# A change to a kernel

A Trainium2 kernel in raw Bass. Each change is traced through the code before it is run; then its result is given, and at the end why.

## The inputs

From the reference program:

~~~python
kernel_name = 'mk_seq_postln_d1_jaxref_r4_af8b33'
~~~

The reference program's inputs, by name, type and shape:

~~~text
L0_attn_x: float32 [8, 1024, 256]
L0_attn_Wq1: float32 [256, 256]
L0_attn_Wq2: float32 [256, 256]
L0_attn_Wk1: float32 [256, 256]
L0_attn_Wk2: float32 [256, 256]
L0_attn_Wv: float32 [512, 256]
L0_attn_Wc: float32 [256, 512]
L0_attn_gn_w: float32 [32]
L0_attn_gn_b: float32 [32]
L0_attn_gamma: float32 [32]
L0_attn_lq1: float32 [16, 1, 1]
L0_attn_lk1: float32 [16, 1, 1]
L0_attn_lq2: float32 [16, 1, 1]
L0_attn_lk2: float32 [16, 1, 1]
L0_ffn_wqkv: float32 [2, 256, 1536]
L0_ffn_q_scale: float32 [2, 64]
L0_ffn_k_scale: float32 [2, 64]
L0_ffn_wo: float32 [2, 512, 256]
L0_ffn_ln_g: float32 [2, 256]
L0_ffn_ln_b: float32 [2, 256]
L0_ffn_w1: float32 [2, 256, 1364]
L0_ffn_b1: float32 [2, 1364]
L0_ffn_w2: float32 [2, 682, 256]
L0_ffn_b2: float32 [2, 256]
~~~

## The kernel

This version passes the check below. Parts that the changes do not touch are left out, as marked.

~~~python
import math
from contextlib import ExitStack
import concourse.bass as bass
from concourse import mybir
F32 = mybir.dt.float32
BF16 = mybir.dt.bfloat16
ALU = mybir.AluOpType
ACT = mybir.ActivationFunctionType
AX_X = mybir.AxisListType.X
P = 128
EPS = 1e-5
NEG = -3.0e38
START = 64
HEADS = 16
HS = 16
VC = 2 * HS
LAMBDA_INIT = 0.8 - 0.6 * math.exp(-0.3 * (12 - 1))
SCALE = 1.0 / math.sqrt(HS)
Q_PARTS = (0, 0, 0, 1, 1, 2)
K_PARTS = (0, 1, 2, 0, 1, 0)
KDIM = HS * len(Q_PARTS)
KALL = KDIM + 2
UNROLL = 4
LAYERS = 2
LHEADS = 8
LD = 64
WIN = 8
HID = 682
HB = 6
HLAST = HID - (HB - 1) * P
HPAIR = 64 + HLAST
NORM_SHIFT = 10
def done(n):
# ... lines 34 to 54 stand in the diff
def slot_of(k):
    return k + (k >= T_AT)
def bank_of(slot):
    return 6 + slot % 2
QKV_SLOTS = 24
VGROUPS = 5
def EXTRA(g, e, nb):
    b, h = divmod(g, HEADS)
# ... lines 63 to 87 left out
def program(nc, d, nb):
    assert nb % 2 == 0
    with ExitStack() as ctx:
        top = [nc.sbuf_base]
        def sb(name, shape, dt):
            n = 2 if dt == BF16 else 4
            for x in shape[1:]:
                n *= x
            at = (top[0] + 31) // 32 * 32
            top[0] = at + n
            return nc.alloc_sbuf_tensor_at(name, shape, dt, offset=at)
        def sem(name):
            s = ctx.enter_context(nc.semaphore(name))
            counters.append(s)
            return s
        counters = []
        ps = ctx.enter_context(nc.psum_tensor("ps", [P, 8, 512], F32))
        psb = ps[:, :, :].bitcast(BF16)
        ones = sb("ones", [P, VC], F32)
        mean_w = sb("mean_w", [P, P], F32)
        eps_c = sb("eps_c", [P, 1], F32)
        identf = sb("identf", [P, P], F32)
# ... lines 110 to 144 stand in the diff
        mv = sb("mv", [P, 4, 2], F32)
        gl = sb("gl", [P, 4], F32)
        ga = sb("ga", [P, 4], F32)
# ... lines 148 to 156 stand in the diff
        tabs = [sb(f"tab{l}", [P, WIN, 4, LD], F32) for l in range(LAYERS)]
# ... lines 158 to 203 left out
        lam_ready = sem("lam_ready")
        proj_full = sem("proj_full")
        high_done = sem("high_done")
        rest_done = sem("rest_done")
        mid_done = sem("mid_done")
        low_done = sem("low_done")
        v_done = sem("v_done")
# ... lines 211 to 217 left out
        st_full = sem("st_full")
        exp_done = sem("exp_done")
# ... lines 220 to 225 stand in the diff
        wy_done = sem("wy_done")
        y_ready = [sem(f"y_ready{p}") for p in range(2)]
# ... lines 228 to 245 left out
        stored = [sem(f"stored{h}") for h in range(2)]
# ... lines 247 to 312 left out
        ALL = nb * HEADS
# ... lines 314 to 318 left out
        block = ctx.enter_context(nc.Block())
        @block.sync
        def _(sp):
# ... lines 322 to 327 left out
            def load_x(b):
                for half in range(2):
                    if b >= 2:
                        sp.wait_ge(z_done, done((b - 2) * 4 + 2 * half + 2))
                    cols = slice(half * 512, half * 512 + 512)
# ... lines 333 to 341 stand in the diff
                if g >= UNROLL:
                    sp.wait_ge(st_full, done((g - 3) * 16))
                for t, parts, n in ((qt, Q_PARTS, 0), (kt, K_PARTS, 2)):
                    sp.wait_ge(low_done, done(b * 16 + 8 * c + 4 + 2 * n))
                    for s in range(6):
                        sp.dma_start(t[HS * s:HS * (s + 1), u, :, :],
                                     part[p0:p0 + HS, parts[s], n:n + 2, c, :]).then_inc(op_ready[u], 16)
            def max_rows(g):
                slot = SLOTS - 1 if g == 0 else AHEAD + (g - 1) * SLOTS + (T_AT if g < ALL - 1 else 0)
                sp.wait_ge(max_free, done(slot + 1))
                for a in range(2):
                    sp.dma_start(qt[KDIM + a:KDIM + a + 1, g % UNROLL, :, :].rearrange("p i (k q) -> p (i k) q", q=P),
                                 mt[16 * a:16 * a + 16, :]).then_inc(mrow_ready, 16)
            def values_out(g):
                b, h = divmod(g, HEADS)
                sp.wait_ge(wy_done, done(g + 1))
                if h == 0 and b:
                    sp.wait_ge(out_full, done(b * 4))
# ... lines 360 to 367 stand in the diff
                sp.dma_start(tile[:], d[name][l].rearrange(f"p ({axes}) -> p {axes}", **sizes)).then_inc(signal, 16)
            def load(lb, half):
# ... lines 370 to 372 left out
                if lb >= nb:
                    sp.wait_ge(storedb[half], sent(lb - nb + 1))
                sp.dma_start(xs[:, :, 1 + half * 512:513 + half * 512],
                             d["sx"][lb, :, :, half * 512:half * 512 + 512].rearrange("c p t -> p c t")).then_inc(xs_ready[half], 16)
            def load_second_phase():
# ... lines 378 to 384 stand in the diff
                sp.dma_start(tabs[1][:], d["tabc"]).then_inc(tab_ready, 16)
# ... lines 386 to 391 left out
            for g in range(ALL):
# ... lines 393 to 405 left out
                if g == ALL - 3:
                    load_second_phase()
# ... lines 408 to 414 stand in the diff
                if n:
                    sp.wait_ge(storedf, sent(n))
                sp.dma_start(xf[:, :, :],
                             d["sx"][b, :, :, half * 512:half * 512 + 512].rearrange("c p t -> p c t")).then_inc(xf_ready, 16)
            def store_last(m):
                n = m - FIRST
                b, half = divmod(n, 2)
# ... lines 422 to 466 left out
        def _(pe):
# ... lines 468 to 470 left out
            def in_columns(bank, lo, hi, weights, moving, start, stop):
                for q in range(4):
                    mmi = pe.matmul(ps[32 * q:32 * q + 32, bank, lo:hi], weights[:, 32 * q:32 * q + 32], moving,
                                    start=start, stop=stop)
                return mmi
# ... lines 476 to 523 left out
            def extra(g, e, part_of):
                what, b, k = EXTRA(g, e, nb)
                bank = 2 * e
# ... lines 527 to 536 left out
            def extra_read(g, e):
# ... lines 538 to 540 left out
                if what == "v":
                    pe.wait_ge(v_done, done(b * 8 + k + 1))
# ... lines 543 to 547 left out
                    pe.wait_ge(lv_done, done(b * 2 + k + 1))
# ... lines 549 to 559 stand in the diff
                pe.wait_ge(max_free, done(slot - 1))
                pe.transpose(psb[0:32, bank_of(slot), 0:P], nm[:, :, :, :].rearrange("p a i k -> p (a i k)"),
                             ident_b[:]).then_inc(max_full, 1)
            def scores(g, kb, i):
                u = g % UNROLL
                if kb == 0:
                    if g:
                        extra_read(g - 1, i)
                    if i == 0:
# ... lines 569 to 594 stand in the diff
                piece(0, k, k)
# ... lines 596 to 607 left out
            for g in range(ALL):
                slot, two = AHEAD + g * SLOTS, g + 2 < ALL
                count = 0
                def pieces(n):
                    nonlocal count
                    if not two:
                        return
                    for k in range(count, count + n):
                        if k == T_AT:
                            max_transpose(g + 1, slot + k)
                        piece(g + 2, k, slot + slot_of(k))
                    count += n
                def next_scores(kb, i, then):
                    follow = (g, kb) if kb < 8 else (g + 1, 0)
# ... lines 622 to 667 stand in the diff
                b, oc, half = nb - 1, n % 2, n // 2
# ... lines 669 to 692 left out
            def project(W, n, bank, kc):
                w, l = W % WIN, W // (nb * WIN)
                at = w * P + 1 - kc
# ... lines 696 to 714 left out
            def values(W, kc):
                m, c = half_of(W), W % 4
                if kc == 0:
                    pe.wait_ge(vt_done, done(W))
                    if W == 0:
                        pe.wait_ge(max_free, done(SLOTS_ALL))
                    if W == 1:
                        pe.wait_ge(cen_done, done((nb - 1) * 2 + 1))
                    if W == 2:
                        pe.wait_ge(cen_done, done((nb - 1) * 2 + 2))
                    if W == 3:
                        pe.wait_ge(lv_done, done((nb - 1) * 2 + 2))
                    if m > 0 and c == 0:
                        pe.wait_ge(xo_done, done(2 * m - 1))
                    if m >= 0 and c == 1:
                        pe.wait_ge(fc_done, done(2 * m + 2))
                    if m >= 0 and c == 2:
                        pe.wait_ge(gv_done, done(m * HB + 5))
                    if m >= 0 and c == 3:
                        pe.wait_ge(hh_done, done(m * HB + 4))
                mmi = project(W, 2, fbank(m, V_USE[c]), kc)
                if kc == 1:
                    mmi.then_inc(v_full, 1)
# ... lines 738 to 754 left out
            def scores(W, hp):
                if W >= LAST:
                    return
# ... lines 758 to 764 stand in the diff
                for q in range(2):
                    rows = slice(64 * q, 64 * q + 64)
                    pe.matmul(ps[:, 4 + q, score_cols(hp, n)], qp[rows, hp, :],
                              kp[rows, hp, :, :].rearrange("p a k -> p (a k)")[:, 0:n], start=True, stop=True).then_inc(s_full, 1)
# ... lines 769 to 776 left out
            def weigh(W, hp):
                n = 1 if W % WIN == 0 else 2
                if hp == 0:
                    pe.wait_ge(vt_done, done(W + 1))
                    pe.wait_ge(o_read, done(W))
                    n_last = half_of(W) - 1 - FIRST
                    if n_last >= 0 and W % 4 == 1:
                        pe.wait_ge(lc_done, done(n_last + 1))
                    if n_last >= 0 and W % 4 == 2:
                        pe.wait_ge(ll_done, done(n_last + 1))
                pe.wait_ge(t_read, done(W * 6 + 3 + hp))
                for a in range(n):
                    for q in range(2):
                        mmi = pe.matmul(ps[64 * q:64 * q + 64, 6, hp * P:(hp + 1) * P],
                                        vt[:, a, (2 * hp + q) * LD:(2 * hp + q + 1) * LD],
                                        ptw[:, hp, 2 * q + a, :], start=a == 0, stop=a == n - 1)
                mmi.then_inc(o_full, 1)
# ... lines 794 to 890 left out
            def ffn_out(m, oc, js, beside):
# ... lines 892 to 898 left out
                for j in js:
                    rows = slice(0, P if j < HB - 1 else HLAST)
# ... lines 901 to 1062 left out
        def _(act):
            act.wait_ge(w_ready, sent(TENSORS_A))
            act.wait_ge(const_ready, done(8))
            act.wait_ge(lam_ready, done(1))
            act.activation(lam_t[:, :, :], lam_t[:, :, :], ACT.Exp, scale=-1.0).then_inc(lam_ready, 1)
            act.preload_act_table_set("natural_log_exp_and_others")
            def high(b, k, bank):
                c, n, half = k // 8, k % 8 // 2, k % 2
                if b and k % 8 == 0:
                    for u in range(UNROLL):
# ... lines 1073 to 1083 stand in the diff
                    act.wait_ge(pv_done, done(((group - VGROUPS) * 4 + 4) * 8))
                act.wait_ge(proj_full, done(b * QKV_SLOTS + 8 + n + 1))
                act.activation(va[:, group % VGROUPS, 4 * t:4 * t + 4, :],
                               ps[:, bank, :].rearrange("p (k e) -> p k e", e=P), ACT.Copy).then_inc(v_done, 1)
            def squares_z(b, half):
                act.wait_ge(cen_done, done(b * 2 + half + 1))
                act.wait_ge(var_full, done(b * 2 + half))
                act.wait_ge(low_done, done(min(b + 2, nb) * 16))
                act.activation(rest[:, :, :], z[:, :, half * 512:half * 512 + 512], ACT.Square).then_inc(sq_done, 1)
            def log_variance(b, half, bank):
                act.wait_ge(var_full, done(b * 2 + half + 1))
                act.wait_ge(norm_done, done(b * 2 + half - 1))
                act.activation(rla[:, half, :], ps[:, bank, :], ACT.Ln, bias=eps_c[:, 0:1]).then_inc(lv_done, 1)
# ... lines 1097 to 1123 stand in the diff
                act.activation(v, mv[:, J % 4:J % 4 + 1, 1], ACT.Ln, bias=eps_c[:, 0:1]).then_inc(gl_done, 1)
                act.wait_ge(gl_done, done(J + 1))
                act.activation(v, v, ACT.Exp, scale=-0.5).then_inc(gr_done, 1)
# ... lines 1127 to 1144 left out
            for s in range(QKV_SLOTS):
# ... lines 1146 to 1149 left out
                else:
                    k = s if s < 8 else s - 8
                    high(0, k, s % 4)
# ... lines 1153 to 1166 stand in the diff
                exps(g, 3)
                exps(g, 4)
                extra_first(g, 0)
                exps(g, 5)
# ... lines 1171 to 1180 stand in the diff
                    return
# ... lines 1182 to 1191 left out
            def values(W):
                act.wait_ge(v_full, done(W + 1))
                act.wait_ge(o_full, done(W * 4))
                act.activation(vt[:, W % 2, :], ps[:, fbank(half_of(W), V_USE[W % 4]), :], ACT.Copy).then_inc(vt_done, 1)
# ... lines 1196 to 1236 left out
            def scale_bias(m):
# ... lines 1238 to 1241 left out
                for kc in range(2):
                    act.activation(cn[:, kc, :], cn[:, kc, :], ACT.Identity,
                                   scale=lnp[:, 0, kc:kc + 1], bias=lnp[:, 1, kc:kc + 1]).then_inc(hn_done, 1)
# ... lines 1245 to 1391 left out
        def _(dve):
            dve.memset(mc[:, :, :, :], NEG).then_inc(const_ready, 1)
            dve.memset(kt[96:128, :, :, :], -1.0).then_inc(const_ready, 1)
            dve.wait_ge(w_ready, sent(TENSORS_A))
            dve.tensor_copy(ident_b[:], identf[:]).then_inc(ident_ready, 1)
            dve.tensor_tensor(lam_t[:, :, :], lam_in[:, 0:2, :], lam_in[:, 2:4, :], ALU.mult).then_inc(lam_ready, 1)
            dve.wait_ge(lam_ready, done(2))
            dve.tensor_scalar(lam_t[:, :, :], lam_t[:, :, :], 1.0, None, ALU.add).then_inc(lam_ready, 1)
            dve.wait_ge(lam_ready, done(3))
            dve.reciprocal(lam_t[:, :, :], lam_t[:, :, :]).then_inc(lam_ready, 1)
# ... lines 1402 to 1409 stand in the diff
            dve.wait_ge(lam_ready, done(8))
            dve.wait_ge(const_ready, done(8))
            def residual(b, k, bank):
                c, n, half = k // 8, k % 8 // 2, k % 2
                dve.wait_ge(high_done, done(b * 16 + k + 1))
                if b * 16 + k >= 2:
# ... lines 1416 to 1428 stand in the diff
                dve.wait_ge(mean_full, done(b * 2 + half + 1))
                dve.tensor_tensor(zh, zh, ps[:, bank, :].unsqueeze(1).broadcast_to([P, 2, 512]),
                                  ALU.subtract).then_inc(cen_done, 1)
            def divide_z(b, half):
                zh = z[:, :, half * 512:half * 512 + 512]
# ... lines 1434 to 1450 stand in the diff
                ins.then_inc(max_free, 1)
            def two_parts(g, slot):
                dve.wait_ge(max_free, done(slot + 1))
                dve.tensor_tensor(mm[:, :, :], mc[:, :, 0, :], mc[:, :, 1, :], ALU.max).then_inc(mx_done, 1)
# ... lines 1455 to 1457 left out
                dve.tensor_tensor(nm[:, 1, :, :], mm[:, :, :], nm[:, 0, :, :], ALU.subtract).then_inc(nm_done, 1)
            def copy_maxima(g, slot):
                dve.wait_ge(max_full, done(slot + 1))
                if g:
                    dve.wait_ge(mrow_ready, sent(2 * g))
# ... lines 1463 to 1474 stand in the diff
                dve.bn_stats(bs[:, J % 4, half, :], ya[:, J % 4, half * 512:half * 512 + 512]).then_inc(bn_done, 1)
            def statistics(J):
                dve.wait_ge(bn_done, done(2 * J + 2))
                dve.bn_aggr(mv[:, J % 4, :], bs[:, J % 4, :, :].rearrange("p a s -> p (a s)")).then_inc(bnag_done, 1)
            def over_time(J):
                j = J % 4
                of = slice(j, j + 1)
# ... lines 1482 to 1509 left out
            for g in range(ALL):
                b, h = divmod(g, HEADS)
                slot = AHEAD + g * SLOTS
# ... lines 1513 to 1562 left out
            def rotate_own(W):
# ... lines 1564 to 1566 left out
                src = ps[:, 0:2, :].rearrange("p a (h e) -> p a h e", e=LD)
# ... lines 1568 to 1572 left out
            def rotate_other(W):
# ... lines 1574 to 1576 left out
                src = ps[:, 0:2, :].rearrange("p a (h e) -> p a h e", e=LD)
# ... lines 1578 to 1614 left out
            def residual(m, oc):
# ... lines 1616 to 1620 left out
                at = slice(1 + m % 2 * 512, 513 + m % 2 * 512)
# ... lines 1622 to 1766 left out
            J = nb * 4 - 1
# ... lines 1768 to 1793 left out
        @block.gpsimd
        def _(pool):
            for s in counters:
                pool.sem_inc(s, START)
            pool.memset(ones[:], 1.0).then_inc(const_ready, 1)
            pool.memset(mean_w[:], 1.0 / 256).then_inc(const_ready, 1)
            pool.memset(eps_c[:], EPS).then_inc(const_ready, 1)
# ... lines 1801 to 1831 stand in the diff
                    for u in range(UNROLL):
                        pool.wait_ge(op_ready[u], sent(12 * ALL // UNROLL))
# ... lines 1834 to 1837 left out
                if 2 <= kb <= 3:
                    par = kb - 2
                    own = window[:, par, par * P:(par + 1) * P]
                    pool.affine_select(out=own, in_=own, compare_op=ALU.is_ge, fill=NEG, base=0,
                                       pattern=[[-1, P]], channel_multiplier=1)
                if 4 <= kb <= 5:
                    par = kb - 4
                    prev = window[:, par, (1 - par) * P:(2 - par) * P]
                    i = pool.affine_select(out=prev, in_=prev, compare_op=ALU.is_ge, fill=NEG, base=0,
# ... lines 1847 to 1860 stand in the diff
                        extra_low(g, kb - 6)
            def combine(W):
                pool.wait_ge(rn_done, done(W + 1))
                pool.wait_ge(rot_done, done(W))
                pool.tensor_tensor(nt[:, :], rn2[:, :], rn2[:, :], ALU.mult).then_inc(nt_done, 1)
                pool.wait_ge(nt_done, done(W * 4 + 1))
                pool.tensor_tensor(nt[:, :], nt[:, :], rn[:, :], ALU.mult).then_inc(nt_done, 1)
# ... lines 1868 to 1871 left out
            def sum_channels(m):
                at = 1 + m % 2 * 512
# ... lines 1874 to 1887 left out
            def final_sum_squares(m):
# ... lines 1889 to 1893 left out
                pool.tensor_tensor(bothf[:, 1, :], sqx[:, 0, :], sqx[:, 1, :], ALU.add).then_inc(lqc_sum, 1)
            combine(0)
            for W in range(LAST):
                m = half_of(W)
                if W + 1 < LAST:
# ... lines 1899 to 1905 stand in the diff
                    sum_channels(m)
# ... lines 1907 to 1916 left out
def rotary_tables(np):
    f = np.float32
    n = WIN * P
    half = np.arange(0, LD, 2, dtype=f)
# ... lines 1921 to 1923 left out
    base = (half + f(0.4 * LD)) / f(1.4 * LD)
# ... lines 1925 to 1927 left out
    rows = [np.concatenate([cos, cos], 1) * np.concatenate([decay, decay], 1) * f(8.0) * up,
# ... lines 1929 to 1931 left out
    tab = np.stack(rows, 1).astype(f)
    return tab.reshape(WIN, P, 4, LD).transpose(1, 0, 2, 3)
def layouts(inp):
    import numpy as np
# ... lines 1936 to 1942 stand in the diff
    out["wc"] = f["attn_Wc"].T.reshape(4, P, 256).transpose(1, 0, 2)
    out["gnp"] = np.stack([np.tile(f["attn_" + n], 4) for n in ("gn_w", "gn_b", "gamma")], 1)
    lam = np.stack([f["attn_" + n].reshape(HEADS) for n in ("lq1", "lq2", "lk1", "lk2")])
    out["lam"] = np.broadcast_to(lam, (P, 4, HEADS))
    out["identf"] = np.eye(P, dtype=np.float32)
    flat = lambda a: a.reshape(LAYERS, a.shape[1], -1)
    out["wqkv"] = flat(f["ffn_wqkv"].reshape(LAYERS, 2, P, 1536).transpose(0, 2, 1, 3))
# ... lines 1950 to 1976 left out
def kernel(**inputs):
# ... lines 1978 to 1983 left out
    nb = laid["x"].shape[0]
# ... lines 1985 to 1989 left out
    d["sx"] = nc.dram_tensor("between_phases", (nb * (LAYERS + 1), 2, P, 1024), _mybir.dt.float32, kind="Internal").ap()
# ... lines 1991 to 1994 left out
~~~

## The check

Each version is built for the chip and then run in the instruction-level simulator with its race detector on. The run must end, and the outputs must be finite and agree with the reference within bounds. A version can fail by a data race, a semaphore race, a deadlock, NaN or inf, wrong values, a read of memory that it has not written, or a refusal by the build. The simulator fills memory that was never written with NaN and refuses most reads of bytes that still belong to an earlier tile. The race detector takes semaphore waits and drains, with what follows from them, as order. Queue order serves between TensorE's matmuls and transposes, except in the row-tile case below; on another engine it does not order a compute instruction's write after an earlier compute instruction's read, whatever the distance. It also counts as data races, when nothing orders them, two engines on one PSUM bank and 32-partition quadrant, reads included; two matmuls from different row tiles of one tiling mode into one bank and quadrant; and two Pool instructions in which different Q7 cores both read or both write the same 16 partitions, the cores being counted from each operand's start partition. A wait on an engine's compute instruction covers its earlier compute instructions. Most reads of SBUF or PSUM bytes last written under another tensor's name are refused, padding included.

## Change 1, to the kernel above

~~~diff
--- before.py
+++ after.py
@@ -34,21 +34,35 @@
     return n + START
 def sent(n):
     return 16 * n + START
+LEFT_HALF = (0, 3, 4, 7)
+RIGHT_HALF = (6, 5, 2, 1)
+Q_ORDER = LEFT_HALF + RIGHT_HALF
+K_ORDER = RIGHT_HALF + LEFT_HALF
+def q_at(block):
+    return Q_ORDER.index(block) * P
+def k_at(block):
+    return K_ORDER.index(block) * P
+def widths(kb):
+    return tuple(P * sum(r >= kb for r in half) for half in (LEFT_HALF, RIGHT_HALF))
 def max_pieces():
     out = []
     for r in range(8):
-        for c0 in range(0, (r + 1) * P, 512):
-            c1 = min(c0 + 512, (r + 1) * P)
-            out.append((r, c0, c1 - c0, c1 == (r + 1) * P))
-    return out
-def halves(kb):
-    out = []
-    for half in range(2):
-        lo, hi = max(kb * P, half * 512), (half + 1) * 512
-        if lo < hi:
-            out.append((half, lo, hi))
+        places = [K_ORDER.index(block) for block in range(r + 1)]
+        lo, hi, own = min(places), max(places) + 1, K_ORDER.index(r)
+        cut = min(hi - lo, (r % 4 + 1))
+        if own == lo and r:
+            mask_at = 384
+            diag, other = (lo, lo + cut), (lo + cut, hi)
+        else:
+            mask_at = 512 - cut * P
+            diag, other = (hi - cut, hi), (lo, hi - cut)
+        if other[0] < other[1]:
+            out.append((r, other[0] * P, (other[1] - other[0]) * P, None))
+        out.append((r, diag[0] * P, cut * P, mask_at))
     return out
 PIECES = max_pieces()
+WHOLE_SUMS = 6
+ADD_PARTS = 8
 SLOTS = 2 * len(PIECES) + 1
 T_AT = 4
 AHEAD = 2 * SLOTS - 1
@@ -110,35 +124,33 @@
         base_ab = top[0]
         wqk = sb("wqk", [P, 2, 4, 2, P], F32)
         wv = sb("wv", [P, 2, 512], F32)
-        lam_in = sb("lam_in", [P, 4, HEADS], F32)
-        lam_t = sb("lam_t", [P, 2, HEADS], F32)
         part = sb("part", [P, 3, 4, 2, 1024], BF16)
         base_qk = top[0]
         qt = sb("qt", [P, UNROLL, 2, 1024], BF16)
         kt = sb("kt", [P, UNROLL, 2, 1024], BF16)
-        pt = sb("pt", [P, 2, 2, 1024], F32)
+        ptiles = [sb(f"pt{n}", [P, 2, w], F32) for n, w in enumerate((1024, 896, 768, 640))]
         base_late = top[0]
         ident_b = sb("ident_b", [P, P], BF16)
-        causal = sb("causal", [P, 512], BF16)
+        causal = sb("causal", [P, 768], BF16)
         wc = sb("wc", [P, 4, 256], F32)
         gnp = sb("gnp", [P, 3], F32)
         gsc = sb("gsc", [P, 2], F32)
-        nlam = sb("nlam", [P, HEADS, VC], F32)
+        nlam = sb("nlam", [P, HEADS], F32)
         xt = sb("xt", [P, 2, 2, 1024], F32)
         rest = sb("rest", [P, 2, 512], F32)
         va = sb("va", [P, VGROUPS, 8, P], F32)
         vs = sb("vs", [P, 2, 8, VC], F32)
-        pt6 = sb("pt6", [P, 2, 256], F32)
         z = sb("z", [P, 2, 1024], F32)
+        lam_in = z[:, 0, 0:4 * HEADS].rearrange("p (n h) -> p n h", h=HEADS)
+        lam_t = z[:, 0, 4 * HEADS:6 * HEADS].rearrange("p (n h) -> p n h", h=HEADS)
         rla = sb("rla", [P, 2, 512], F32)
         junk = sb("junk", [P, 2, 512], BF16)
         mc = sb("mc", [P, 2, 2, 8], F32)
         mm = sb("mm", [P, 2, 8], F32)
         nm = sb("nm", [P, 2, 2, 8], BF16)
         mt = sb("mt", [32, P], BF16)
-        ev = sb("ev", [P, 1024], F32)
-        wy = sb("wy", [P, 2, 1024], F32)
-        rb = wy[0:64, 0, :]
+        wy = sb("wy", [P, 2, 512], F32)
+        rb = sb("rb", [P, 512], F32)
         ya = sb("ya", [P, 4, 1024], F32)
         yb = sb("yb", [P, 1024], F32)
         bs = sb("bs", [P, 4, 2, 6], F32)
@@ -148,9 +160,10 @@
         gb = sb("gb", [P, 4], F32)
         assert top[0] <= nc.sbuf_top, top[0]
         def probs(kb):
-            return pt6 if kb == 6 else pt[:, kb % 2, :, :]
-        def first(kb):
-            return 6 * P if kb == 6 else 0
+            return ptiles[(0, 1, 2, 3, 1, 2, 3, 2)[kb]]
+        def part_cols(n, half):
+            at = 512 * (1 - half if n < 2 else half)
+            return slice(at, at + 512)
         top[0] = base_ab
         window = sb("window", [P, 2, 256], F32)
         wqkv0 = sb("wqkv0", [P, 2, 1536], F32)
@@ -220,6 +233,8 @@
         masked = sem("masked")
         vs_ready = sem("vs_ready")
         pv_done = sem("pv_done")
+        add_done = sem("add_done")
+        sums_done = sem("sums_done")
         ev_done = sem("ev_done")
         ln_done = sem("ln_done")
         rb_done = sem("rb_done")
@@ -333,9 +348,11 @@
                     sp.dma_start(xt[:, b % 2, :, cols], d["x"][b, :, :, cols].rearrange("c p t -> p c t")).then_inc(x_ready[b % 2 * 2 + half], 16)
             def store_x(b):
                 for half in range(2):
-                    cols = slice(half * 512, half * 512 + 512)
                     sp.wait_ge(norm_done, done(b * 2 + half + 1))
-                    sp.dma_start(d["sx"][b, :, :, cols].rearrange("c p t -> p c t"), z[:, :, cols]).then_inc(stored[half], 16)
+                    for n in range(4 * half, 4 * half + 4):
+                        block = K_ORDER[n]
+                        sp.dma_start(d["sx"][b, :, :, block * P:(block + 1) * P].rearrange("c p t -> p c t"),
+                                     z[:, :, n * P:(n + 1) * P]).then_inc(stored[half], 16)
             def operands(g):
                 b, h = divmod(g, HEADS)
                 u, c, p0 = h % UNROLL, h // 8, HS * (h % 8)
@@ -360,8 +377,10 @@
                 if h % 4 == 0 and g:
                     sp.wait_ge(ysum_done, done(g // 4))
                 rows = slice(VC * (h % 4), VC * (h % 4 + 1))
-                sp.dma_start(ya[rows, h // 4, :], wy[64:96, h % 2, :]).then_inc(y_ready[h % 2], 16)
-                sp.dma_start(yb[rows, :], wy[96:128, h % 2, :]).then_inc(y_ready[h % 2], 16)
+                for half in range(2):
+                    cols, at = slice(512 - 512 * half, 1024 - 512 * half), 64 * half
+                    sp.dma_start(ya[rows, h // 4, cols], wy[at:at + 32, h % 2, :]).then_inc(y_ready[h % 2], 16)
+                    sp.dma_start(yb[rows, cols], wy[at + 32:at + 64, h % 2, :]).then_inc(y_ready[h % 2], 16)
             def fill(tile, name, l, signal):
                 axes = " ".join("ijkm"[:len(tile.shape) - 1])
                 sizes = {x: n for x, n in zip("jkm", tile.shape[2:])}
@@ -378,7 +397,7 @@
                 for u in range(UNROLL):
                     sp.wait_ge(op_ready[u], sent(12 * ALL // UNROLL))
                 for half in range(2):
-                    sp.wait_ge(stored[half], sent(1))
+                    sp.wait_ge(stored[half], sent(4))
                 load(0, 0)
                 fill(wqkv[0], "wqkv", 0, wq_ready[0])
                 sp.dma_start(scl[:], d["scl"]).then_inc(tab_ready, 16)
@@ -408,7 +427,7 @@
             values_out(ALL - 1)
             store_x(nb - 1)
             for half in range(2):
-                sp.wait_ge(stored[half], sent(nb))
+                sp.wait_ge(stored[half], sent(4 * nb))
             def load_first(m):
                 n = m - FIRST
                 b, half = divmod(n, 2)
@@ -549,11 +568,12 @@
             def piece(g, k, slot):
                 r, c0, w, _ = PIECES[k % 12]
                 u, i = g % UNROLL, k // 12
+                at = q_at(r)
                 if k == 0:
                     pe.wait_ge(op_ready[u], sent((g - u) * 3 + 12))
                 if slot >= 2:
                     pe.wait_ge(max_free, done(slot - 1))
-                in_columns(bank_of(slot), 0, w, qt[0:KDIM, u, i, r * P:(r + 1) * P],
+                in_columns(bank_of(slot), 0, w, qt[0:KDIM, u, i, at:at + P],
                            kt[0:KDIM, u, i, c0:c0 + w], True, True).then_inc(max_full, 1)
             def max_transpose(g, slot):
                 pe.wait_ge(nm_done, done(g + 1))
@@ -569,26 +589,38 @@
                         pe.wait_ge(mrow_ready, sent(2 * g + 2))
                 if g or kb or i:
                     pe.wait_ge(exp_done, done(g * 16 + 2 * kb + i - 1))
-                for half, lo, hi in halves(kb):
-                    mmi = in_columns(2 * i + half, lo - half * 512, hi - half * 512,
-                                     kt[0:KALL, u, i, kb * P:(kb + 1) * P], qt[0:KALL, u, i, lo:hi], True, True)
-                mmi.then_inc(st_full, 1)
-            def values(g, kb, n):
-                half, lo, hi = halves(kb)[n]
-                if kb == 0 and g:
-                    pe.wait_ge(ev_done, done(g * 2 + (half - 1)))
-                if n == 0:
-                    if kb == 0:
-                        pe.wait_ge(vs_ready, done(g + 1))
-                    pe.wait_ge(masked, done(g * 8 + kb + 1))
+                left, right = widths(kb)
+                own = kt[0:KALL, u, i, k_at(kb):k_at(kb) + P]
+                if kb < 4:
+                    in_columns(2 * i, 512 - left, 512, own, qt[0:KALL, u, i, 512 - left:512], True, True)
+                    in_columns(2 * i + 1, 0, right, own, qt[0:KALL, u, i, 512:512 + right], True, True).then_inc(st_full, 1)
+                else:
+                    in_columns(2 * i + 1, 0, left + right, own, qt[0:KALL, u, i, 512 - left:512 + right],
+                               True, True).then_inc(st_full, 1)
+            def in_halves(bank, kb, weights):
+                left, right = widths(kb)
                 for q in range(4):
-                    i = q % 2
-                    v = va[:, (g // 4) % VGROUPS, kb, VC * (g % 4):VC * (g % 4 + 1)]
-                    w = (v, vs[:, g % 2, kb, :])[i] if q < 2 else ones[:]
-                    mmi = pe.matmul(ps[32 * q:32 * q + 32, 4 + half, lo - half * 512:hi - half * 512], w,
-                                    probs(kb)[:, i, lo - first(kb):hi - first(kb)], start=kb == 0, stop=kb == 4 * half + 3)
-                if n == len(halves(kb)) - 1:
-                    mmi.then_inc(pv_done, 1)
+                    i, half = q % 2, q // 2
+                    lo, hi = ((512 - left, 512), (0, right))[half]
+                    if lo < hi:
+                        mmi = pe.matmul(ps[32 * q:32 * q + 32, bank, lo:hi], weights[i],
+                                        probs(kb)[:, i, half * left:half * left + hi - lo],
+                                        start=kb == 0, stop=kb == 7 - half)
+                return mmi
+            def values(g, kb):
+                if kb == 0:
+                    if g:
+                        pe.wait_ge(ev_done, done(g))
+                    pe.wait_ge(vs_ready, done(g + 1))
+                pe.wait_ge(masked, done(g * 8 + kb + 1))
+                v = va[:, (g // 4) % VGROUPS, k_at(kb) // P, VC * (g % 4):VC * (g % 4 + 1)]
+                in_halves(4, kb, (v, vs[:, g % 2, k_at(kb) // P, :])).then_inc(pv_done, 1)
+            def sums(g, kb):
+                if kb == 0:
+                    if g:
+                        pe.wait_ge(ln_done, done(g))
+                    pe.wait_ge(add_done, done((g + 1) * ADD_PARTS))
+                in_halves(5, kb, (ones[:], ones[:])).then_inc(sums_done, 1)
             for s in range(16):
                 first_projection(s)
             for k in range(24):
@@ -622,46 +654,51 @@
                     if follow[0] < ALL:
                         scores(follow[0], follow[1], i)
                     pieces(then)
-                def weigh(kb, n, then):
-                    values(g, kb, n)
+                def weigh(kb, then):
+                    values(g, kb)
+                    pieces(then)
+                def total(kb, then):
+                    sums(g, kb)
                     pieces(then)
                 def unit(e, part_of, then):
                     extra(g, e, part_of)
                     pieces(then)
                 next_scores(1, 0, 1)
                 next_scores(1, 1, 1)
-                weigh(0, 0, 1)
+                weigh(0, 1)
                 next_scores(2, 0, 1)
-                weigh(0, 1, 1)
                 if g == ALL - 2:
                     max_transpose(g + 1, slot)
                 next_scores(2, 1, 1)
-                weigh(1, 0, 2)
-                weigh(1, 1, 0)
+                weigh(1, 2)
                 next_scores(3, 0, 1)
                 next_scores(3, 1, 1)
-                weigh(2, 0, 0)
-                weigh(2, 1, 1)
-                next_scores(4, 0, 0)
-                weigh(3, 0, 1)
-                weigh(3, 1, 1)
+                weigh(2, 1)
+                next_scores(4, 0, 1)
+                weigh(3, 1)
                 next_scores(4, 1, 1)
                 unit(0, 0, 0)
                 unit(0, 1, 1)
                 next_scores(5, 0, 1)
                 next_scores(5, 1, 0)
+                total(0, 0)
                 unit(1, 0, 1)
                 unit(1, 1, 0)
+                total(3, 1)
                 next_scores(6, 0, 0)
                 next_scores(6, 1, 1)
-                weigh(4, 0, 1)
-                weigh(5, 0, 0)
+                weigh(4, 0)
+                total(4, 1)
+                weigh(5, 0)
+                total(5, 1)
                 next_scores(7, 0, 0)
-                next_scores(7, 1, 2)
+                next_scores(7, 1, 1)
                 next_scores(8, 0, 1)
                 next_scores(8, 1, 1)
-                weigh(6, 0, 1)
-                weigh(7, 0, 0)
+                weigh(6, 0)
+                total(6, 1)
+                weigh(7, 0)
+                total(7, 0)
             pe.wait_ge(exp_done, done(ALL * 16))
             pe.wait_ge(k2_ready, done(3))
             def tail_out(n, f):
@@ -758,7 +795,8 @@
                 if hp == 0:
                     pe.wait_ge(t_read, done(W * 6 + 2))
                 if W == 0 and hp == 0:
-                    pe.wait_ge(ev_done, done(ALL * 2))
+                    pe.wait_ge(ev_done, done(ALL))
+                    pe.wait_ge(ln_done, done(ALL))
                 if hp % 2 == 0:
                     pe.wait_ge(s_read, done(W * 4 + hp))
                 n = P if W % WIN == 0 else 256
@@ -1073,11 +1111,11 @@
                         last = (b - 1) * HEADS + 8 * c + 4 + u
                         act.wait_ge(op_ready[u], sent((last - u) * 3 + 12))
                 act.wait_ge(proj_full, done(b * QKV_SLOTS + (k if k < 8 else k + 8) + 1))
-                act.activation(part[:, 0, n, c, half * 512:half * 512 + 512], ps[:, bank, :], ACT.Copy).then_inc(high_done, 1)
+                act.activation(part[:, 0, n, c, part_cols(n, half)], ps[:, bank, :], ACT.Copy).then_inc(high_done, 1)
             def middle(b, k):
                 c, n, half = k // 8, k % 8 // 2, k % 2
                 act.wait_ge(rest_done, done(b * 16 + k + 1))
-                act.activation(part[:, 1, n, c, half * 512:half * 512 + 512], rest[:, k % 2, :], ACT.Copy).then_inc(mid_done, 1)
+                act.activation(part[:, 1, n, c, part_cols(n, half)], rest[:, k % 2, :], ACT.Copy).then_inc(mid_done, 1)
             def keep_v(b, n, bank):
                 group, t = b * 4 + n // 2, n % 2
                 if t == 0 and group >= VGROUPS:
@@ -1097,27 +1135,51 @@
             def inverse_deviation_z(b, half):
                 act.wait_ge(lv_done, done(b * 2 + half + 1))
                 act.activation(rla[:, half, :], rla[:, half, :], ACT.Exp, scale=-0.5).then_inc(rs_done, 1)
+            def place_values(g):
+                b, h = divmod(g, HEADS)
+                v = va[:, (g // 4) % VGROUPS, :, VC * (h % 4):VC * (h % 4 + 1)]
+                act.wait_ge(v_done, done(b * 8 + h // 4 * 2 + 2))
+                if g >= 2:
+                    act.wait_ge(pv_done, done((g - 1) * 8))
+                act.activation(vs[:, g % 2, :, :], v, ACT.Copy, scale=nlam[:, h:h + 1]).then_inc(vs_ready, 1)
             def exps(g, kb):
+                if kb == 0 and g:
+                    act.wait_ge(sums_done, done((g - 1) * WHOLE_SUMS + 1))
+                if kb == 1 and g:
+                    act.wait_ge(sums_done, done((g - 1) * WHOLE_SUMS + 3))
+                if kb == 2 and g:
+                    act.wait_ge(sums_done, done(g * WHOLE_SUMS))
+                if kb == 3 and g:
+                    act.wait_ge(sums_done, done((g - 1) * WHOLE_SUMS + 5))
+                if kb == 4:
+                    act.wait_ge(pv_done, done(g * 8 + 2))
+                    act.wait_ge(add_done, done(g * ADD_PARTS + 4))
+                if kb == 5:
+                    act.wait_ge(pv_done, done(g * 8 + 3))
+                    act.wait_ge(add_done, done((g + 1) * ADD_PARTS))
+                if kb == 6:
+                    act.wait_ge(sums_done, done(g * WHOLE_SUMS + 2))
+                if kb == 7:
+                    act.wait_ge(sums_done, done(g * WHOLE_SUMS + 4))
+                left, right = widths(kb)
                 for i in range(2):
                     act.wait_ge(st_full, done(g * 16 + 2 * kb + i + 1))
-                    if i == 0 and kb == 0 and g:
-                        act.wait_ge(pv_done, done(g * 8 - 3))
-                    if i == 0 and kb and g * 8 + kb >= 2:
-                        act.wait_ge(pv_done, done(g * 8 + kb - 1))
-                    act.activation(probs(kb)[:, i, kb * P - first(kb):1024 - first(kb)],
-                                   ps[:, 2 * i:2 * i + 2, :].rearrange("p a q -> p (a q)")[:, kb * P:1024],
-                                   ACT.Exp, scale=SCALE).then_inc(exp_done, 1)
-            def copy_out(g, half):
-                act.wait_ge(pv_done, done(g * 8 + 4 * half + 4))
-                if half == 0:
-                    act.wait_ge(wy_done, done(g))
-                act.activation(ev[:, half * 512:half * 512 + 512], ps[:, 4 + half, :], ACT.Copy).then_inc(ev_done, 1)
+                    if kb < 4:
+                        src = ps[:, 2 * i:2 * i + 2, :].rearrange("p a q -> p (a q)")[:, 512 - left:512 + right]
+                    else:
+                        src = ps[:, 2 * i + 1, 0:left + right]
+                    act.activation(probs(kb)[:, i, 0:left + right], src, ACT.Exp, scale=SCALE).then_inc(exp_done, 1)
+            def copy_out(g):
+                act.wait_ge(pv_done, done(g * 8 + 8))
+                if g >= 2:
+                    act.wait_ge(y_ready[g % 2], sent(g // 2 * 4))
+                act.activation(wy[:, g % 2, :], ps[:, 4, :], ACT.Copy).then_inc(ev_done, 1)
+                act.wait_ge(sums_done, done((g + 1) * WHOLE_SUMS))
+                act.wait_ge(wy_done, done(g))
+                act.activation(rb[:, :], ps[:, 5, :], ACT.Ln).then_inc(ln_done, 1)
             def invert(g):
-                act.wait_ge(ev_done, done(g * 2 + 2))
-                act.wait_ge(wy_done, done(g))
-                act.activation(rb, ev[64:128, :], ACT.Ln).then_inc(ln_done, 1)
                 act.wait_ge(ln_done, done(g + 1))
-                act.activation(rb, rb, ACT.Exp, scale=-1.0).then_inc(rb_done, 1)
+                act.activation(rb[:, :], rb[:, :], ACT.Exp, scale=-1.0).then_inc(rb_done, 1)
             def over_time(J):
                 v = gl[:, J % 4:J % 4 + 1]
                 act.wait_ge(bnag_done, done(J + 1))
@@ -1153,14 +1215,18 @@
                     if k % 8:
                         middle(0, k - 1)
             middle(0, 15)
+            place_values(0)
             for g in range(ALL):
                 b, h = divmod(g, HEADS)
                 exps(g, 0)
                 if g:
-                    copy_out(g - 1, 1)
+                    copy_out(g - 1)
                 exps(g, 1)
                 if g:
                     invert(g - 1)
+                if g + 1 < ALL:
+                    place_values(g + 1)
+                if g:
                     if h % 4 == 1 and g > 4:
                         over_time(g // 4 - 1)
                 exps(g, 2)
@@ -1171,10 +1237,9 @@
                 extra_second(g, 0)
                 extra_first(g, 1)
                 exps(g, 6)
-                copy_out(g, 0)
                 exps(g, 7)
                 extra_second(g, 1)
-            copy_out(ALL - 1, 1)
+            copy_out(ALL - 1)
             invert(ALL - 1)
             def squares(W):
                 if W >= LAST:
@@ -1402,8 +1467,7 @@
             dve.wait_ge(lam_ready, done(4))
             dve.tensor_tensor(lam_t[:, 0, :], lam_t[:, 1, :], lam_t[:, 0, :], ALU.subtract).then_inc(lam_ready, 1)
             dve.wait_ge(lam_ready, done(5))
-            dve.tensor_scalar(nlam[:, :, :], lam_t[:, 0, :].unsqueeze(2).broadcast_to([P, HEADS, VC]),
-                              -LAMBDA_INIT, None, ALU.add).then_inc(lam_ready, 1)
+            dve.tensor_scalar(nlam[:, :], lam_t[:, 0, :], -LAMBDA_INIT, None, ALU.add).then_inc(lam_ready, 1)
             dve.tensor_tensor(gsc[:, :], gnp[:, 0:2], gnp[:, 2:3].broadcast_to([P, 2]), ALU.mult).then_inc(lam_ready, 1)
             dve.wait_ge(lam_ready, done(7))
             dve.tensor_scalar(gsc[:, :], gsc[:, :], 1.0 - LAMBDA_INIT, None, ALU.mult).then_inc(lam_ready, 1)
@@ -1416,13 +1480,13 @@
                     dve.wait_ge(low_done, done(b * 16 + k - 1))
                 if b >= 2 and k == 0:
                     dve.wait_ge(var_full, done((b - 2) * 2 + 2))
-                dve.tensor_tensor(rest[:, k % 2, :], ps[:, bank, :], part[:, 0, n, c, half * 512:half * 512 + 512],
+                dve.tensor_tensor(rest[:, k % 2, :], ps[:, bank, :], part[:, 0, n, c, part_cols(n, half)],
                                   ALU.subtract).then_inc(rest_done, 1)
             def add_x(b, n, bank):
                 oc, cols = n % 2, slice(n // 2 * 512, n // 2 * 512 + 512)
                 dve.wait_ge(out_full, done(b * 4 + n + 1))
                 if b:
-                    dve.wait_ge(stored[n // 2], sent(b))
+                    dve.wait_ge(stored[n // 2], sent(4 * b))
                 dve.tensor_tensor(z[:, oc, cols], ps[:, bank, :], xt[:, b % 2, oc, cols], ALU.add).then_inc(z_done, 1)
             def centre_z(b, half, bank):
                 zh = z[:, :, half * 512:half * 512 + 512]
@@ -1434,17 +1498,18 @@
                 dve.wait_ge(rs_done, done(b * 2 + half + 1))
                 dve.tensor_tensor(zh, zh, rla[:, half, :].unsqueeze(1).broadcast_to([P, 2, 512]), ALU.mult).then_inc(norm_done, 1)
             def piece(g, k, slot):
-                r, c0, w, diag = PIECES[k % 12]
+                r, c0, w, mask_at = PIECES[k % 12]
                 i, bank = k // 12, bank_of(slot)
                 dve.wait_ge(max_full, done(slot + 1))
                 if k == 0 and g:
                     dve.wait_ge(mx_done, done(g))
-                into = mc[:, i, c0 // 512, r:r + 1]
-                if diag:
+                at = Q_ORDER.index(r)
+                into = mc[:, i, int(mask_at is None), at:at + 1]
+                if mask_at is not None:
                     if slot >= 2:
                         dve.wait_ge(max_free, done(slot - 1))
                     ins = dve.tensor_tensor_reduce(out=junk[:, bank - 6, 0:w], in0=ps[:, bank, 0:w],
-                                                   in1=causal[:, 512 - w:512], scale=1.0, scalar=NEG,
+                                                   in1=causal[:, mask_at:mask_at + w], scale=1.0, scalar=NEG,
                                                    op0=ALU.add, op1=ALU.max, accum_out=into)
                 else:
                     ins = dve.reduce_max(into, ps[:, bank, 0:w], AX_X)
@@ -1463,12 +1528,10 @@
                 dve.tensor_copy(mt[:, :], psb[0:32, bank_of(slot), 0:P]).then_inc(max_free, 1)
             def normalise_head(g):
                 dve.wait_ge(rb_done, done(g + 1))
-                if g >= 2:
-                    dve.wait_ge(y_ready[g % 2], sent(g - g % 2))
-                dve.tensor_tensor(wy[64:128, g % 2, :], ev[0:64, :], rb, ALU.mult).then_inc(wy_done, 1)
+                dve.tensor_tensor(wy[:, g % 2, :], wy[:, g % 2, :], rb[:, :], ALU.mult).then_inc(wy_done, 1)
             def sum_group(J):
                 for p in range(2):
-                    dve.wait_ge(y_ready[p], sent(4 * J + 4))
+                    dve.wait_ge(y_ready[p], sent(8 * J + 8))
                 dve.tensor_tensor(ya[:, J % 4, :], ya[:, J % 4, :], yb[:, :], ALU.add).then_inc(ysum_done, 1)
             def half_statistics(J, half):
                 dve.wait_ge(ysum_done, done(J + 1))
@@ -1801,31 +1864,19 @@
             pool.memset(causal[:], 0.0).then_inc(const_ready, 1)
             pool.memset(junk[:], 0.0).then_inc(const_ready, 1)
             pool.wait_ge(const_ready, done(7))
-            pool.affine_select(out=causal[:], in_=causal[:], compare_op=ALU.is_ge, fill=NEG, base=512 - P,
+            pool.affine_select(out=causal[:, 0:512], in_=causal[:, 0:512], compare_op=ALU.is_ge, fill=NEG, base=512 - P,
                                pattern=[[-1, 512]], channel_multiplier=1).then_inc(const_ready, 1)
             pool.wait_ge(lam_ready, done(8))
             def low_parts(b, k):
                 c, n, half = k // 8, k % 8 // 2, k % 2
                 pool.wait_ge(mid_done, done(b * 16 + k + 1))
-                pool.tensor_tensor(part[:, 2, n, c, half * 512:half * 512 + 512], rest[:, k % 2, :],
-                                   part[:, 1, n, c, half * 512:half * 512 + 512], ALU.subtract).then_inc(low_done, 1)
-            def place_values(g):
-                b, h = divmod(g, HEADS)
-                v = va[:, (g // 4) % VGROUPS, :, VC * (h % 4):VC * (h % 4 + 1)]
-                if h % 4 == 0:
-                    pool.wait_ge(v_done, done(b * 8 + h // 2 + 2))
-                if g >= 2:
-                    pool.wait_ge(pv_done, done((g - 1) * 8))
-                pool.tensor_tensor(vs[:, g % 2, :, :], v, nlam[:, h:h + 1, :].broadcast_to([P, 8, VC]),
-                                   ALU.mult).then_inc(vs_ready, 1)
+                pool.tensor_tensor(part[:, 2, n, c, part_cols(n, half)], rest[:, k % 2, :],
+                                   part[:, 1, n, c, part_cols(n, half)], ALU.subtract).then_inc(low_done, 1)
             def extra_low(g, e):
                 what, b, k = EXTRA(g, e, nb)
                 if what == "qk":
                     low_parts(b, k)
-            for k in range(8):
-                low_parts(0, k)
-            place_values(0)
-            for k in range(8, 16):
+            for k in range(16):
                 low_parts(0, k)
             def window_step(kb):
                 if kb == 1:
@@ -1847,14 +1898,30 @@
                                            pattern=[[1, P]], channel_multiplier=-1)
                     if kb == 5:
                         i.then_inc(k2_ready, 1)
+            def mask(g, kb):
+                pool.wait_ge(exp_done, done(g * 16 + 2 * kb + 2))
+                left, right = widths(kb)
+                at = 0 if kb in LEFT_HALF else left + right - P
+                diag = probs(kb)[:, :, at:at + P]
+                pool.affine_select(out=diag, in_=diag, compare_op=ALU.is_ge, fill=0.0, base=0,
+                                   pattern=[[0, 2], [1, P]], channel_multiplier=-1).then_inc(masked, 1)
+            def add_part(g, n):
+                kb, i, part_of = n // 4 + 1, n % 4 // 2, n % 2
+                w = sum(widths(kb)) // 2
+                if n == 0:
+                    pool.wait_ge(pv_done, done(g * 8 + 1))
+                if n % 4 == 0:
+                    pool.wait_ge(masked, done(g * 8 + kb + 1))
+                if n >= 4:
+                    pool.wait_ge(add_done, done(g * ADD_PARTS + 2 * (n % 4 // 2) + 2))
+                into = probs(0)[:, i, P + part_of * w:P + (part_of + 1) * w]
+                pool.tensor_tensor(into, into, probs(kb)[:, i, part_of * w:(part_of + 1) * w], ALU.add).then_inc(add_done, 1)
+            AFTER_MASK = ((), (0, 1), (2, 3), (4,), (5, 6), (7,), (), ())
             for g in range(ALL):
                 for kb in range(8):
-                    pool.wait_ge(exp_done, done(g * 16 + 2 * kb + 2))
-                    diag = probs(kb)[:, :, kb * P - first(kb):(kb + 1) * P - first(kb)]
-                    pool.affine_select(out=diag, in_=diag, compare_op=ALU.is_ge, fill=0.0, base=0,
-                                       pattern=[[0, 2], [1, P]], channel_multiplier=-1).then_inc(masked, 1)
-                    if kb == 1 and g + 1 < ALL:
-                        place_values(g + 1)
+                    mask(g, kb)
+                    for n in AFTER_MASK[kb]:
+                        add_part(g, n)
                     if g == ALL - 2:
                         window_step(kb)
                     if kb >= 6:
@@ -1899,7 +1966,7 @@
                     combine(W + 1)
                 if W == 3:
                     for half in range(2):
-                        pool.wait_ge(stored[half], sent(nb))
+                        pool.wait_ge(stored[half], sent(4 * nb))
                     pool.memset(xm[:, :, 0:1], 0.0).then_inc(edge_ready, 1)
                 if m >= 0 and W % 4 == 0:
                     final_channels(m - 1)
@@ -1936,7 +2003,8 @@
     f = {k.removeprefix("L0_"): np.asarray(v) for k, v in inp.items()}
     out = {}
     nb = f["attn_x"].shape[0]
-    out["x"] = f["attn_x"].transpose(0, 2, 1).reshape(nb, 2, P, 1024)
+    x = f["attn_x"].transpose(0, 2, 1).reshape(nb, 2, P, 8, P)
+    out["x"] = x[:, :, :, list(K_ORDER), :].reshape(nb, 2, P, 1024)
     w = np.stack([f["attn_" + n].T for n in ("Wq1", "Wq2", "Wk1", "Wk2")])
     out["wqk"] = w.reshape(4, 2, P, 2, P).transpose(2, 1, 0, 3, 4)
     out["wv"] = f["attn_Wv"].T.reshape(2, P, 512).transpose(1, 0, 2)
~~~

### Trace

1. Hunks in order.
 - Orders: `Q_ORDER` = 0,3,4,7,6,5,2,1; `K_ORDER` = 6,5,2,1,0,3,4,7; new `PIECES`, `WHOLE_SUMS`, `ADD_PARTS`.
 - SBUF: `lam_in`, `lam_t` become views of `z`; `ptiles` of widths 1024, 896, 768, 640; `causal` 768 wide; `nlam` [P,16]; `wy` [P,2,512]; own `rb`; `ev`, `pt6` removed.
 - `part_cols` swaps halves for n<2.
 - Semaphores: `add_done`, `sums_done` added; `stored` 4 per batch; `y_ready` 4 DMAs per head; `ev_done` one per head.
 - PE: scores in 512-centred columns; `values` to bank 4, `sums` to bank 5.
 - ACT: `place_values`, `exps` waits, `copy_out`, `invert`.
 - DVE: pieces, `normalise_head`, `sum_group`.
 - Pool: `mask`, `add_part`.
 - Host: x permuted by `K_ORDER`.

2. Widths. `widths(kb)` by (left, right): kb0 (512,512); kb1 (384,512); kb2 (384,384); kb3 (384,256); kb4 (256,256); kb5 (128,256); kb6 (128,128); kb7 (128,0). Q left order is 0,3,4,7, so r>=kb is a suffix of it; right order 6,5,2,1 gives a prefix. Query columns 512-left to 512+right are exactly r>=kb. Sums 1024, 896, 768, 640, 512, 384, 256, 128. Tiles by `probs`: kb4 to tile 1 (896), kb5 to tile 2 (768), kb6 to tile 3 (640), kb7 to tile 2. All fit.

3. Do the projections place blocks right? x is in K_ORDER, so the first 512 columns are blocks 6,5,2,1. K (n>=2) goes to `half`, matching K_ORDER. Q (n<2) goes to `1-half`: blocks 0,3,4,7 come first, then 6,5,2,1, which is Q_ORDER. V block lies at `k_at(kb)//P`, and `va` is filled in x's order. Consistent.

4. Max pieces. r=0: place 4; lo=4, hi=5, cut=1; r is 0, so mask_at=384, diag (4,5). r=1: places 4,3; lo=3, own=3; cut=2; mask_at 384, diag (3,5): own block first under causal 384..640. Causal[384:512] is the triangle: base 384+p-j>=0, at j=384 gives p-col>=0. Columns 512..768 stay 0. r=2: lo 2, cut 3, mask 384..768: fits. r=3: places 2..5, own=5=hi-1; cut=4, mask_at 0. r=4: lo 2, hi 7, cut=1: diag (6,7), mask_at 384; other (2,6), 512 wide. r=5: lo=1, hi=7, cut 2, diag (1,3), other (3,7). r=6: cut 3, diag (0,3), other (3,7). r=7: diag (4,8), other (0,4). Total 12 pieces, so `k % 12`, SLOTS=25 and `T_AT` hold. r<4 has one piece, into mc[...,0,at]; the others also fill index 1, and the r<4 entries there keep NEG from `mc` memset. In r=5, is every column of places 1..6 a block <=5? Places 1..6 are 5,2,1,0,3,4. Yes; r=2 gives 2,1,0.

5. `mc` column is `Q_ORDER.index(r)`, so the transposed maxima land in Q order. `qt[...]` receives them `(i k) q`, consistent.

6. `lam_in` in z: `lam_ready` reaches 8 through reads of `lam_t`. First write to `z` is `add_x` on DVE after `dve.wait_ge(lam_ready, done(8))`; the nlam reader count 6 is covered. The ACT Exp is earlier in that chain. Same name `z`. `lam_ready` increments: 1, ACT 2, 3, 4, 5, nlam 6, gsc 7, last 8. Closed. The load of `lam_in` names a slice of z; `lam_in[:, 0:2, :]` is a legal AP.

7. `place_values` on ACT: reader of `nlam`; ACT waited only `lam_ready done(1)` at the head. Does it later order after nlam? place_values(0) comes after `middle(0,15)`, which waits `rest_done` 16; `residual` on DVE runs after `dve.wait_ge(lam_ready, done(8))`. So ordered. Its v wait: `done(b*8 + h//4*2 + 2)`, the group's two pieces; g+1's v are kept by ACT itself in extras, for b>0 during earlier heads. vs reuse: g waits `pv_done (g-1)*8`, which covers head g-2. `va` released by pv_done alone: vs copies precede pv. For the ACT copy of va itself to be visible, the v_done wait is explicit.

8. Sums order on PE: total(0), total(3), total(4), total(5), total(6), total(7): six, matching WHOLE_SUMS. Tile 0 accumulates kb1 (after P columns, n 0..3) and kb2 (n 4..7). Is column P right? kb0 columns: Q places 0..7; kb1 begins at place 1, width 896 = P..1024. kb2: left 384, right 384, begins at place 1: P..896. `w` = 448 and 384. Part tests: n=4 writes P..P+384, overlapping n=0's P..P+448; wait for `add_done g*8+2` covers n=0,1 for i=0. n=6,7 wait 4. n=5 covers 512..896, spanning n=0 and n=1: covered. Pool n=0 waits pv_done g*8+1, so values(0) read the unsummed tile first. Values 0 needs the mask only. Good. It is a Pool in-place operation; consecutive cores keep their own partitions.

9. Sums coverage: start at kb==0 sets all columns; kb0's total includes 1,2. Later stop: half 0 kb7, half 1 kb6. For kb 6, half 0 lo=384..512 and half 1 0..128; kb7 half 1 empty. Starts: q=0..3 in separate quadrants, each `start` clearing its own. q=0,1 write columns 0..512 for half 0, q=2,3 for half 1. Rows 0..31 v, 32..63 vs, i = 0 and 1; quadrants 64..127 the other half. Normalise divides whole tile; `values_out` sends at=0 to cols 512..1024 for half 0? Half 0 is Q left = 0,3,4,7, which in K_ORDER is places 4..7, i.e. 512..1024. Right.

10. Tile reuse in `exps`. kb0 overwrites tile 0: waits sums (g-1)*6+1, total 0. kb1, tile 1, last used by kb4 of g-1: total(4) is third: +3, its values earlier on PE. Its adds were before. kb3, tile 3, used by kb6: total(6) is fifth: +5. kb2, tile 2, used by kb7: g*6. kb4 overwrites kb1's tile: pv 2, adds 4. kb5: pv 3, all adds. kb6 over kb3: sums 2, total(3). kb7 over kb5: sums 4, total(5). Pool masks of those tiles precede values. All closed.

11. Deadlock question: ACT exps(g,2) for g>0 waits sums of g-1 complete. PE order: next_scores(8) for head g-1, total(7), then next_scores(1) etc. of g. total(7) needs masked 8 of g-1, from exps(g-1,7). No wait on head g's exps except scores bank exp(g,0), later. exps(g,5) waits add_done all 8: adds n=7 follow mask(g,5) in `AFTER_MASK`. Index 5 is `(7,)`, and mask(g,5) waits `exp_done g*16 + 12`, which is exps(g,5).

12. Is n=7 really placed after mask 5? `AFTER_MASK = ((), (0, 1), (2, 3), (4,), (5, 6), (7,), (), ())`: kb=1 gives 0,1; kb=2 gives 2,3; kb=3 gives 4; kb=4 gives 5,6; kb=5 gives 7. Pool runs `mask(g, 5)` first, waiting for exps(g,5) both halves. exps(g,5) waits first on `act.wait_ge(add_done, done((g + 1) * ADD_PARTS))`, i.e. 8 for g=0. Before mask(0,5) only parts 0..6, seven increments, have been issued. Does any other line increment `add_done`? The printed diff has just one, in `add_part`, and its end counts 8 per head only with n=7. ACT is in order, so nothing passes the wait; exp_done stands at 10 for head 0 while mask(0,5) requires 12. PE also stops: `total(0)` waits add_done 8. The cycle is ACT exps(0,5) → Pool add_part(0,7) → Pool mask(0,5) → ACT exps(0,5).

13. Remaining places. kb4 waits add_done 4 of the head, parts 0..3, issued after masks 1 and 2: no cycle there. `copy_out` writes wy[g%2] after y_ready `g//2*4` DMAs of parity g%2: heads g-2 and back number g//2, four each. rb is rewritten after `wy_done done(g)`. `stored` at 4 per half per batch agrees everywhere printed. ACT and PE have banks 4 and 5 apart through `ev_done`, `ln_done`.

14. Forecast. Races, widths and masks close on printed lines. The circular wait in step 12 is fixed by program order on two in-order queues and is met in head 0 on every schedule, before any output is stored. The run is expected to stall there.

Verdict before the run: it deadlocks (chance of passing: 3 in 100).

### Result

The version deadlocked.

~~~text
DeadlockException: Deadlock detected!
simulate(): machine quiescent with 46 timeline(s) still parked — deadlock:
  core 0 I-205: parked on SemWait { wait: SyncWait { sync_type: semaphore, id: 124, ant_name: Some("st_full"), wait_mode: sem_ge_imm, wait_value: Some(80), wait_reg: None }, receive_overhead_ns: 0 }
  core 0 I-4328: parked on SemWait { wait: SyncWait { sync_type: semaphore, id: 129, ant_name: Some("add_done"), wait_mode: sem_ge_imm, wait_value: Some(72), wait_reg: None }, receive_overhead_ns: 29 }
  core 0 I-58323: parked on SemWait { wait: SyncWait { sync_type: semaphore, id: 129, ant_name: Some("add_done"), wait_mode: sem_ge_imm, wait_value: Some(72), wait_reg: None }, receive_overhead_ns: 4 }
[cut]
~~~

## Trying a fix

Step 12 found it. The two waits on `add_done` for 72 are `done(8)` in `exps(0, 5)` and `sums(0, 0)`; `st_full` for 80 fits the later `operands(4)`. Part 7 must leave the Pool queue before `mask(g, 5)`, while the tile guard stays.

~~~diff
--- before.py
+++ after.py
@@ -1917,5 +1917,5 @@
                 into = probs(0)[:, i, P + part_of * w:P + (part_of + 1) * w]
                 pool.tensor_tensor(into, into, probs(kb)[:, i, part_of * w:(part_of + 1) * w], ALU.add).then_inc(add_done, 1)
-            AFTER_MASK = ((), (0, 1), (2, 3), (4,), (5, 6), (7,), (), ())
+            AFTER_MASK = ((), (0, 1), (2, 3), (4,), (5, 6, 7), (), (), ())
             for g in range(ALL):
                 for kb in range(8):
~~~

Part 7 now follows `mask(g, 4)`, which needs only `exps(g, 4)`, and that needs parts 0 to 3. All eight counts can therefore arrive before `exps(g, 5)` overwrites the tile of block 2, and `total(0)` is released too. The count per head stays 8 and part 7 still waits for parts 2 and 3. What remains is a later fault, in left-out waits or in the second phase, that the early stall hid; the printed waits close. Chance of passing: 86 in 100.

The patched version passed the check.

The run confirms that the forecast held: head 0 and all later heads run to the end with correct outputs (not run on a chip). The patch cures the fault. It gives up only the placing of part 7 behind `mask(g, 5)`, which now queues behind that part. By the printed waits, part 7 could also be issued under entry 3 of `AFTER_MASK`, after part 4; no run tested that.

## Why change 1 failed

The rule is that a wait cannot be met when the increment it needs stands, on an in-order queue, behind an instruction that needs a result which the waiting engine gives only after that wait. It comes from the code and from the Trainium skill's page on debugging hangs, which names unsatisfiable semaphore waits as a cause. Before the change `exps` waited on `pv_done`, and of the masks that count needed only those of earlier blocks. A chip would hang too (not run).

The trace in hindsight. The forecast was right, and by the true cause. Step 12 decided it. Step 8 is wrong in "Values 0 needs the mask only": `values` at `kb == 0` also waits on `vs_ready`, and on `ev_done` for every head after the first. The forecast does not rest on that sentence.

The parked value 72 settles that head 0 stalls, as step 12 said, and that the kb 4 wait for four parts was met, as step 13 said. The patched version, which keeps the tile mapping, the widths and the sums order, supports steps 2 and 10 and the column ranges and part waits of step 8. Step 6 takes the load of `lam_in` on trust; those lines are left out.

To carry over. When work is spread over an engine's in-order schedule by a table such as `AFTER_MASK`, check for each wait on its count that the last increment which the wait counts is issued before any instruction which itself needs a result that the waiting engine gives only after the wait.
